# Feed-forward tail: PE turns of the last hidden tiles moved earlier, with the final two chunks unrolled on the tensor engine

A Trainium2 kernel in raw Bass, reviewed for correctness before it was run.

## The reference

~~~python
import numpy as np
import jax
import jax.numpy as jnp
def _softmax(x, axis=-1):
    return jax.nn.softmax(x, axis=axis)
def _gelu(x):
    return jax.nn.gelu(x, approximate=True)
def _silu(x):
    return jax.nn.silu(x)
def _sigmoid(x):
    return jax.nn.sigmoid(x)
def _layernorm(x, axis=-1, eps=1e-05):
    m = jnp.mean(x, axis=axis, keepdims=True)
    v = jnp.var(x, axis=axis, keepdims=True)
    return (x - m) / jnp.sqrt(v + eps)
def _scatter_add(tgt, idx, src, axis=0):
    return tgt.at[idx].add(src)
def _segment_sum(src, seg, n):
    return jax.ops.segment_sum(src, seg, n)
kernel_name = 'mk_sandwich_d1_jaxref_r8_ff4c01'
def setup_inputs(seed: int=0):
    np.random.seed(seed)
    _w = jnp.asarray
    def _L0_attn_setup():
        import jax, jax.numpy as jnp
        import numpy as np
        B, S, EMB = (2, 256, 512)
        NHEADS, KVHEADS, HEAD_D = (32, 8, 128)
        SPLITS = (NHEADS * HEAD_D, KVHEADS * HEAD_D, KVHEADS * HEAD_D)
        key = jax.random.key(seed)
        k1, k2, k3 = jax.random.split(key, 3)
        q = jax.random.normal(k1, (B, S, EMB), dtype=jnp.float32)
        w_qkv = jax.random.normal(k2, (sum(SPLITS), EMB), dtype=jnp.float32) * 0.02
        w_dense = jax.random.normal(k3, (EMB, NHEADS * HEAD_D), dtype=jnp.float32) * 0.02
        return {'q': q, 'w_qkv': w_qkv, 'w_dense': w_dense}
    _L0_attn_in = _L0_attn_setup()
    def _L0_ffn_setup():
        import jax, jax.numpy as jnp
        import numpy as np
        BS = 128
        FP8_MAX = 448.0
        def act_quant(x):
            T, K = x.shape
            xb = x.reshape(T, K // BS, BS)
            amax = jnp.max(jnp.abs(xb), axis=-1)
            scale = amax / FP8_MAX + 1e-12
            xq = (xb / scale[:, :, None]).reshape(T, K)
            return (xq, scale)
        def linear_dsv3(x, wq, w_scale):
            T, K = x.shape
            N = wq.shape[0]
            xq, xs = act_quant(x)
            xdq = (xq.reshape(T, K // BS, BS) * xs[:, :, None]).reshape(T, K)
            wdq = (wq.reshape(N // BS, BS, K // BS, BS) * w_scale[:, None, :, None]).reshape(N, K)
            return xdq @ wdq.T
        key = jax.random.key(seed)
        ks = jax.random.split(key, 4)
        DIM, INTER = (512, 1792)
        def make_qweight(k, n, m):
            w = jax.random.normal(k, (n, m), dtype=jnp.float32) * 0.02
            wb = w.reshape(n // BS, BS, m // BS, BS)
            amax = jnp.max(jnp.abs(wb), axis=(1, 3))
            scale = amax / FP8_MAX + 1e-12
            wq = (wb / scale[:, None, :, None]).reshape(n, m)
            return (wq, scale)
        x = jax.random.normal(ks[0], (2, 128, DIM), dtype=jnp.float32)
        w1, w1_scale = make_qweight(ks[1], INTER, DIM)
        w3, w3_scale = make_qweight(ks[2], INTER, DIM)
        w2, w2_scale = make_qweight(ks[3], DIM, INTER)
        return {'x': x, 'w1': w1, 'w1_scale': w1_scale, 'w3': w3, 'w3_scale': w3_scale, 'w2': w2, 'w2_scale': w2_scale}
    _L0_ffn_in = _L0_ffn_setup()
    _d = {'L0_attn_q': _L0_attn_in['q'], 'L0_attn_w_qkv': _L0_attn_in['w_qkv'], 'L0_attn_w_dense': _L0_attn_in['w_dense'], 'L0_ffn_w1': _L0_ffn_in['w1'], 'L0_ffn_w1_scale': _L0_ffn_in['w1_scale'], 'L0_ffn_w3': _L0_ffn_in['w3'], 'L0_ffn_w3_scale': _L0_ffn_in['w3_scale'], 'L0_ffn_w2': _L0_ffn_in['w2'], 'L0_ffn_w2_scale': _L0_ffn_in['w2_scale']}
    _x0 = _d['L0_attn_q']
    _d['L0_attn_q'] = jax.random.normal(jax.random.fold_in(jax.random.key(seed), 1), (1, 1024, 512), dtype=_x0.dtype)
    del _x0
    return _d
def reference(L0_attn_q, L0_attn_w_qkv, L0_attn_w_dense, L0_ffn_w1, L0_ffn_w1_scale, L0_ffn_w3, L0_ffn_w3_scale, L0_ffn_w2, L0_ffn_w2_scale):
    def _L0_attn_ref(q, w_qkv, w_dense):
        import jax, jax.numpy as jnp
        import numpy as np
        B, S, EMB = (2, 256, 512)
        NHEADS, KVHEADS, HEAD_D = (32, 8, 128)
        SPLITS = (NHEADS * HEAD_D, KVHEADS * HEAD_D, KVHEADS * HEAD_D)
        Bq, Sq, _ = q.shape
        qkv = q @ w_qkv.T
        qs, ks, vs = jnp.split(qkv, np.cumsum(SPLITS)[:-1], axis=-1)
        G = NHEADS // KVHEADS
        qh = qs.reshape(Bq, Sq, KVHEADS, G, HEAD_D)
        kh = ks.reshape(Bq, Sq, KVHEADS, HEAD_D)
        vh = vs.reshape(Bq, Sq, KVHEADS, HEAD_D)
        scale = 1.0 / jnp.sqrt(jnp.float32(HEAD_D))
        scores = jnp.einsum('bskgd,btkd->bkgst', qh, kh) * scale
        causal = jnp.tril(jnp.ones((Sq, Sq), dtype=bool))
        scores = jnp.where(causal, scores, jnp.finfo(scores.dtype).min)
        probs = jax.nn.softmax(scores, axis=-1)
        attn = jnp.einsum('bkgst,btkd->bskgd', probs, vh)
        attn = attn.reshape(Bq, Sq, NHEADS * HEAD_D)
        return attn @ w_dense.T
    def _L0_ffn_ref(x, w1, w1_scale, w3, w3_scale, w2, w2_scale):
        import jax, jax.numpy as jnp
        import numpy as np
        BS = 128
        FP8_MAX = 448.0
        def act_quant(x):
            T, K = x.shape
            xb = x.reshape(T, K // BS, BS)
            amax = jnp.max(jnp.abs(xb), axis=-1)
            scale = amax / FP8_MAX + 1e-12
            xq = (xb / scale[:, :, None]).reshape(T, K)
            return (xq, scale)
        def linear_dsv3(x, wq, w_scale):
            T, K = x.shape
            N = wq.shape[0]
            xq, xs = act_quant(x)
            xdq = (xq.reshape(T, K // BS, BS) * xs[:, :, None]).reshape(T, K)
            wdq = (wq.reshape(N // BS, BS, K // BS, BS) * w_scale[:, None, :, None]).reshape(N, K)
            return xdq @ wdq.T
        B, S, D = x.shape
        xf = x.reshape(-1, D)
        g = linear_dsv3(xf, w1, w1_scale)
        u = linear_dsv3(xf, w3, w3_scale)
        h = jax.nn.silu(g) * u
        y = linear_dsv3(h, w2, w2_scale)
        return y.reshape(B, S, D)
    x = L0_attn_q
    x = x + _layernorm(_L0_attn_ref(_layernorm(x, axis=-1), L0_attn_w_qkv, L0_attn_w_dense), axis=-1)
    x = x + _layernorm(_L0_ffn_ref(_layernorm(x, axis=-1), L0_ffn_w1, L0_ffn_w1_scale, L0_ffn_w3, L0_ffn_w3_scale, L0_ffn_w2, L0_ffn_w2_scale), axis=-1)
    return x
_drawn_inputs = setup_inputs
def setup_inputs(seed=0):
    import zlib
    import numpy as np
    out = dict(_drawn_inputs(seed))
    spreads = {}
    factors = {}
    for name, (base, spread) in spreads.items():
        noise = np.random.default_rng([zlib.crc32(name.encode()), seed]).standard_normal(out[name].shape)
        drawn = base * np.exp(spread * noise) if base else spread * noise
        out[name] = jnp.asarray(drawn.astype(out[name].dtype))
    for name, factor in factors.items():
        out[name] = (out[name] * factor).astype(out[name].dtype)
    return out
~~~

## The kernel before

This version passed the check below.

Parts that the change does not touch are left out, as marked.

~~~python
from contextlib import ExitStack
import concourse.bass as bass
from concourse import mybir
F32 = mybir.dt.float32
F32R = mybir.dt.float32r
ALU = mybir.AluOpType
ACT = mybir.ActivationFunctionType
AXX = mybir.AxisListType.X
P = 128
BANK = 512
KB = 1024
NEG = -1.0e38
EPS = 1e-5
FP8_MAX = 448.0
SCALE_FLOOR = 1e-12
def sandwich_kernel(nc, x, w_v, w_qk, w_dense, w_up, w_down, s_up, s_down, out):
    S, D = x.shape
    G, HG = w_dense.shape[0], w_dense.shape[2]
    KT = D // P
    NT = S // P
    C = w_up.shape[0]
    CW = w_up.shape[3] // 2
    CB = CW // P
    SCALE = float(P) ** -0.5
    TPB = BANK // P
    T = G * NT
    HALVES = w_qk.shape[0]
    QUADS = 2 * HALVES
    UNITS = 2 * NT
    assert D == BANK and HG == TPB and KT == 4 and G == 8 and NT == 8 and C % 2 == 1 and 2 * CW == BANK
    ORDER = [t for a in range(NT // 2) for t in (NT // 2 - 1 - a, NT - 1 - a)]
    LAST = ORDER[:NT - 2] + [ORDER[NT - 1], ORDER[NT - 2]]
    TILES = ORDER * (G - 1) + LAST
    A11, A12, A22, S1, S2, S3, S4 = range(7)
    B11, B21, T1, T2, T3, T4, B22 = range(7)
    PRODUCTS = [("P1", 0, A11, B11), ("P6", 1, S2, T2), ("P2", 0, A12, B21), ("P7", 2, S3, T3), ("P5", 3, S1, T1),
# ... lines 37 to 42 left out
    VALUES = ([(i, 0) for i in range(NT)] + [(i, 1) for i in range(NT // 2, NT)] + [(i, 1) for i in range(NT // 2)])
    def p_banks(t):
        return (TILES[t] + TPB) // TPB
    PIECES_KV = 4
    LAG, RING = 4, 4
    LAST_TURNS = 3
    SPAN = P // HG
    SWAPPED = range(3, T - NT, 2)
    SWAPS = {4: (3, 2, 1), 5: (3, 2, 1), 6: (3, 2, 1), 7: (3, 2, 1, 0)}
    POOL_LOW = {4: (), 5: (), 6: (), 7: (3,)}
# ... lines 53 to 143 left out
    ATTENTION = [item for t in range(2) for item in step_items(t)]
# ... lines 145 to 155 left out
    PE_MOVES = {("P",): 0.6, ("P", 0, 0, 0): -15.9, ("P", 0, 0, 1): -11.4, ("P", 0, 0, 2): -12.6, ("P", 0, 0, 3): -4.4,
# ... lines 157 to 168 left out
    ACT_MOVES = {("H",): -0.6, ("O",): 1.2, ("RKV",): -23.7, ("RQ",): -10.2, ("E", 0, 0): -21.6, ("E", 0, 2): -29.8,
# ... lines 170 to 179 left out
    DVE_MOVES = {("A",): 2.9, ("O",): 0.6, ("E", 0, 0): -31.4, ("E", 0, 1): -12.6, ("E", 0, 3): 8.4, ("O", 0): -4.7,
# ... lines 181 to 198 left out
    POOL_MOVES = {("D",): 7.5, ("E",): 5.5, ("HP",): -15.9, ("RKV",): 1.1, ("E", 0, 0): 0.6, ("E", 0, 1): 2.9,
# ... lines 200 to 214 left out
    TURN = {item: k for k, item in enumerate(item for item in ATTENTION if item[0] == "P")}
    T_ATT = len(TURN)
    assert T_ATT % 2 == 0
    SOFT = {item: k for k, item in enumerate([(0, u) for u in range(HG)] + [item[1:] for item in ATTENTION if item[0] == "S"])}
    assert list(SOFT)[HG:] == [item[1:] for item in ATTENTION if item[0] == "E"]
    LAST_SCORE = [max(SOFT[t, u] for u in range(HG)) for t in range(T)]
    ACT_NORMS = {("P", 59, 1, 3): [("square_y", 0), ("norm_y", 0)], ("P", 60, 0, 0): [("square_x1", 0), ("square_y", 1)],
# ... lines 222 to 231 left out
    DVE_NORMS = {("S", 60, 1): [("means", 0), ("sum_y", 0)], ("A", 58): [("sum_y", 1), ("offset_y", 0)],
# ... lines 233 to 242 left out
    POOL_NORMS = {("A", 55): [("up_0", 0)], ("E", 58, 0): [("up_0", 1)], ("E", 58, 2): [("up_0", 2)],
# ... lines 244 to 252 left out
    NORM_KINDS = {kind for table in (ACT_NORMS, DVE_NORMS, POOL_NORMS) for put in table.values() for kind, _ in put}
# ... lines 254 to 261 left out
    with ExitStack() as ctx:
# ... lines 263 to 265 left out
        def sem(name):
            return ctx.enter_context(nc.semaphore(name))
        PARTS = ("hi", "lo")
# ... lines 269 to 331 left out
        v_scr = nc.dram_tensor("v_scr", [G, P, NT, P], F32, kind="Internal").ap()
        k_scr = nc.dram_tensor("k_scr", [G, P, S], F32, kind="Internal").ap()
        q_scr = nc.dram_tensor("q_scr", [G * HG, P, S], F32, kind="Internal").ap()
        h_scr = nc.dram_tensor("h_scr", [RING, P, CW], F32, kind="Internal").ap()
        p_scr = nc.dram_tensor("p_scr", [HG, P, S], F32, kind="Internal").ap()
        psS = ctx.enter_context(nc.psum_tensor("psS", [P, 2, S], F32))
        psT = ctx.enter_context(nc.psum_tensor("psT", [P, 2, BANK], F32))
        psOY = ctx.enter_context(nc.psum_tensor("psOY", [P, 2, BANK], F32))
# ... lines 340 to 412 left out
        MASKS = 4 + HG + 2 * (HG - 1)
        FIRST_KV = {11: (0, 1), 12: (2, 3)}
        FIRST_Q = {13: 0, 14: 1}
# ... lines 416 to 554 left out
        def _(pool):
            PIECES = KT + CB
# ... lines 557 to 615 left out
            def prepare(c, slot, k):
# ... lines 617 to 623 left out
                scales = table[:, bass.ds(col, n)].unsqueeze(2).broadcast_to([P, n, P])
                step = c * (2 * PIECES) + 2 * k
                nc.gpsimd.tensor_tensor(blocks, blocks, scales, ALU.mult).then_inc(ffn_step, 1)
                pool.wait_ge(ffn_step, step + 1)
                wait_apart()
                nc.gpsimd.tensor_scalar(hi, source, 1.0, 1.0, ALU.mult, ALU.mult).then_inc(ffn_step, 1)
                pool.wait_ge(ffn_step, step + 2)
                low(lo, source, hi).then_inc(done, 1)
                if k == PIECES - 1:
                    pool.wait_ge(up_ready, c * KT + KT)
                    pool.wait_ge(down_ready, c * CB + CB)
                    pool.sem_inc(ffn_free, 1)
            def quantise_hidden(n, m):
                pool.wait_ge(h_scaled, n + 1)
                if not isinstance(n, int) or n >= RING:
                    pool.wait_ge(h_turned, n - (RING - 1))
                wait_apart()
                tile = hidden[:, m % RING, :]
                for b in range(CB):
                    to = tile[:, b * P:(b + 1) * P]
                    if not isinstance(n, int) or n < C * NT - LAST_TURNS:
                        to = tile.rearrange("p (c b x) -> p b c x", c=HG, b=CB)[:, b]
                    last = nc.gpsimd.tensor_scalar(to, columns_of(h_sb[:, m % 2, b * P:(b + 1) * P], to),
                                                   hr[:, m % 2, b:b + 1], hs[:, m % 2, b:b + 1], ALU.mult, ALU.mult)
                last.then_inc(h_ready, 1)
            def columns_of(block_, like):
                return block_ if len(like.shape) == 2 else block_.rearrange("p (c x) -> p c x", c=HG)
            def inverse_deviation(rs, var, n, squared, done):
                pool.wait_ge(squared, n + 1)
                nc.gpsimd.tensor_tensor(rs[:, n:n + 1], var[:, n:n + 1], half[:, 0:1], ALU.pow).then_inc(done, 1)
            def residual(n):
                i = LAST[n]
                pool.wait_ge(x_in[i], 32)
                pool.wait_ge(yn_ready, n + 1)
# ... lines 658 to 678 left out
            def feed_forward_chunk(c, slot, following):
                for i in range(NT):
                    quantise_hidden(c * NT + i, (0 if slot == 0 else NT) + i)
                    if following:
                        if i == 0:
# ... lines 684 to 687 left out
                        if i < PIECES:
                            prepare(c + 1, 1 - slot, i)
                    elif i >= LAG:
                        finish(i - LAG)
            def finish(s):
                if s < NT:
                    inverse_root(rstd, mv, s, stat_fin, rstd_fin)
                if s >= 1:
                    i = LAST[s - 1]
                    pool.wait_ge(z_ready, s)
                    nc.gpsimd.tensor_tensor(x1[:, i, :], x1[:, i, :], y[:, i, :], ALU.add).then_inc(fin_ready, 1)
# ... lines 699 to 722 left out
            for q in range(QUADS):
                n = q // 2 + 1
                if q % 2 == 0 and n < HALVES:
                    weight_sums(n)
                    if n == 1:
                        pool.wait_ge(tf_lo, 4)
                    else:
                        pool.wait_ge(p_full, 7 * 2 * (n - 1))
                    weight_blocks(n)
                for piece in FIRST_KV.get(q, ()):
                    restore_kv(0, piece)
                if q in FIRST_Q:
                    restore_q(FIRST_Q[q])
                if q >= QUADS - 4 + 1 and q < QUADS - 1:
                    for h in (0, 1) if q == QUADS - 3 else (2, 3):
                        split_dense(0, h)
            pool.wait_ge(p_full, 7 * (QUADS - 2))
# ... lines 740 to 746 left out
            for item in with_norms(in_order(POOL_MOVES), POOL_NORMS):
# ... lines 748 to 777 left out
                elif kind in NORM_KINDS:
                    norms(*item)
            with pool.Fori(0, (C - 3) // 2) as r:
                for e in range(2):
                    feed_forward_chunk(2 * r + 1 + e, (1 + e) % 2, True)
            feed_forward_chunk(C - 2, 1, True)
            feed_forward_chunk(C - 1, 0, False)
            for s in range(NT - LAG, NT + 0):
                finish(s)
        @block.scalar
        def _(act):
# ... lines 789 to 850 left out
            def norms(kind, n):
                i, col = LAST[n], slice(n, n + 1)
                if kind == "square_y":
                    act.wait_ge(mean_y, n + 1)
# ... lines 855 to 867 left out
            def hi_of_xn1(i):
                act.wait_ge(t_full, T_ATT + i + 1)
                nc.scalar.copy(tile_of(xn1T[0], LAST[i]),
                               psT[:, i % 2, :].rearrange("p (a b) -> p a b", b=P)).then_inc(t_hi, 1)
            def silu_gate(n, slot):
                act.wait_ge(gu_full, n + 1)
                nc.scalar.activation(g_sb[:, slot, :], psS[:, slot, 0:CW], ACT.Silu).then_inc(g_done, 1)
            def hi_of_hidden(n, m):
                act.wait_ge(h_turned, n + 1)
                if not isinstance(n, int) or n >= RING:
                    act.wait_ge(d_full, n - (RING - 1))
                nc.scalar.copy(hT[0][:, m % RING, :], hidden_turned[:, m % 2, :]).then_inc(ht_hi, 1)
            def hi_of_last(n, slot):
                act.wait_ge(ht_full, n - (C * NT - LAST_TURNS) + 1)
                nc.scalar.copy(hT[0][:, n % RING, :], psS[:, slot, BANK:BANK + CW]).then_inc(ht_hi, 1)
            def copy_down(n):
                act.wait_ge(d_full, n + 1)
                nc.scalar.copy(y[:, LAST[n], :], psOY[:, n % 2, :]).then_inc(d_done, 1)
            act.wait_ge(const_ready, 1)
            nc.scalar.copy(half[:, 1:2], half[:, 0:1])
# ... lines 888 to 910 left out
            for q in range(QUADS):
# ... lines 912 to 922 left out
                n = q // 2 + 1
                if q % 2 == 0 and n < HALVES:
                    if n == 1:
                        act.wait_ge(tf_lo, 4)
                    else:
                        act.wait_ge(p_full, 7 * 2 * (n - 1))
                    weight_blocks(n)
                    weight_sums(n)
                for piece in FIRST_KV.get(q, ()):
                    restore_kv(0, piece)
                if q in FIRST_Q:
                    restore_q(FIRST_Q[q])
            exponentials(0, 2)
            exponentials(0, 3)
            for item in with_norms(in_order(ACT_MOVES), ACT_NORMS):
                kind, *args = item
                if kind == "P":
                    hi_of_turn(item)
                elif kind in ("H", "HP"):
                    hi_of_swap(*args, swap_hi if kind == "H" else swap_hi_pool)
                elif kind == "E":
                    exponentials(*args)
                elif kind == "RKV":
                    restore_kv(*args)
                elif kind == "RQ":
                    restore_q(*args)
                elif kind == "O":
                    act.wait_ge(o_full, args[0] + 1)
                    nc.scalar.copy(by_head(oT[0]), from_units(psO)).then_inc(o_hi, 1)
                elif kind == "X":
                    hi_of_xn1(*args)
                elif kind == "GU":
                    silu_gate(args[0], args[0] % 2)
                elif kind == "TH":
                    hi_of_hidden(args[0], args[0])
                elif kind == "DN":
                    copy_down(*args)
                elif kind in NORM_KINDS:
                    norms(*item)
            with act.Fori(0, (C - 3) // 2) as r:
                for m in range(2 * NT):
                    n = (2 * NT) * r + NT + m
                    silu_gate(n, m % 2)
                    hi_of_hidden(n - LAG + 1, NT + m - LAG + 1)
            for n in range((C - 2) * NT, C * NT):
                silu_gate(n, n % 2)
                hi_of_hidden(n - LAG + 1, n - LAG + 1)
            for n in range(C * NT - LAST_TURNS, C * NT):
                hi_of_last(n, n % 2)
        @block.vector
        def _(dve):
            own = [0]
            def link(instruction):
                own[0] += 1
                instruction.then_inc(own_step, 1)
                dve.wait_ge(own_step, own[0])
            def lo_part(dst, source, hi):
                return nc.vector.tensor_tensor(dst, source, hi.bitcast(F32), ALU.subtract)
            def statistics(src, s, means, done, negmean=None):
                link(nc.vector.bn_stats(st[:, s % 2, :], src))
                link(nc.vector.bn_aggr(means[:, s, :], st[:, s % 2, :]))
                if negmean is not None:
                    nc.vector.tensor_scalar(negmean[:, s:s + 1], means[:, s, 0:1], -1.0, None, ALU.mult)
                nc.vector.tensor_scalar(means[:, s, 1:2], means[:, s, 1:2], EPS, None, ALU.add).then_inc(done, 1)
            def normalise(dst, src, means, rs, s):
                return nc.vector.tensor_scalar(dst, src, means[:, s, 0:1], rs[:, s:s + 1], ALU.subtract, ALU.mult)
            def x_statistics(i):
                dve.wait_ge(x_in[i], 16)
                link(nc.vector.bn_stats(st[:, i % 2, :], xt[:, i, :]))
                link(nc.vector.bn_aggr(mv[:, i, :], st[:, i % 2, :]))
                nc.vector.tensor_scalar(mv[:, i, 1:2], mv[:, i, 1:2], EPS, None, ALU.add).then_inc(stat_x, 1)
            def x_offset(i):
                dve.wait_ge(rstd_x, i + 1)
                nc.vector.tensor_scalar(nmean[:, i:i + 1], mv[:, i, 0:1], rstd[:, i:i + 1], -1.0, ALU.mult,
                                        ALU.mult).then_inc(offset_x, 1)
            def lo_of_x(i):
                dve.wait_ge(x_hi, i + 1)
                bank = psS[:, i % 4 // 2, i % 2 * BANK:(i % 2 + 1) * BANK]
                lo_part(x_rows(xf[1], i), bank.rearrange("p (k c) -> p k c", c=P), x_rows(xf[0], i)).then_inc(x_lo, 1)
            def values_weight(k):
                dve.wait_ge(wv_hi, k + 1)
                lo_part(wv[1][:, k, 0:BANK], raw[0][:, k, :], wv[0][:, k, 0:BANK]).then_inc(wv_lo_dve, 1)
            def activation_sum(k):
                b11, b12 = xT32[:, 0:2, 0:BANK], xT32[:, 0:2, BANK:S]
                b21, b22 = xT32[:, 2:4, 0:BANK], xT32[:, 2:4, BANK:S]
                a, b = ((b12, b11), (b22, tsum[:, 0]), (b22, b12), (tsum[:, 1], b21))[k]
                if k == 0:
# ... lines 1010 to 1020 left out
            def masked_max(t, h):
# ... lines 1022 to 1027 left out
                out, scores = whole_row(t, h)[:, 0:n], psS[:, SOFT[t, h] % 2, first:first + n]
                if swapped(t, h) and h < HG - 1:
                    dve.wait_ge(const_ready, MASKS + 3 * (HG - 1))
                    out, scores = (u.rearrange("p (c x) -> p c x", c=HG) for u in (out, scores))
# ... lines 1032 to 1055 left out
            def add_projection(t):
# ... lines 1057 to 1062 left out
                elif t < NT:
                    nc.vector.tensor_copy(tile, psY).then_inc(y_done, 1)
                else:
                    nc.vector.tensor_tensor(tile, psY, tile, ALU.add).then_inc(y_done, 1)
            def norms(kind, n):
# ... lines 1068 to 1076 left out
                elif kind == "offset_x1":
                    i = LAST[n]
                    dve.wait_ge(rstd_x1, n + 1)
                    nc.vector.tensor_scalar(xoff[:, col], xmean[:, i:i + 1], rstd1[:, col], None,
# ... lines 1081 to 1092 left out
            def tile_scales(n):
                tile, slot = y[:, LAST[n], :], n % 2
                dve.wait_ge(x1n_ready, n + 1)
                link(block_max(tile, amax[:, slot, :]))
# ... lines 1097 to 1103 left out
            def lo_of_xn1(i):
                hi, lo = (tile_of(t, LAST[i]) for t in xn1T)
                dve.wait_ge(t_hi, T_ATT + i + 1)
                lo_part(lo, psT[:, i % 2, :].rearrange("p (a b) -> p a b", b=P), hi).then_inc(t_done, 1)
            def make_hidden(n, slot):
                dve.wait_ge(g_done, n + 1)
                if not isinstance(n, int) or n >= 2:
                    dve.wait_ge(h_ready, n - 1)
                nc.vector.tensor_tensor(h_sb[:, slot, :], psS[:, slot, CW:2 * CW], g_sb[:, slot, :],
# ... lines 1113 to 1119 left out
            def turn_hidden(n, m, loads):
                dve.wait_ge(h_in[m % RING], loads)
                if not isinstance(n, int) or n >= 2:
                    dve.wait_ge(ht_done, n - 1)
                nc.vector.transpose(hidden_turned[:, m % 2, :].rearrange("p (k a q) -> p a k q", k=CB, a=HG),
                                    hidden[:, m % RING, :].rearrange("p (a k x) -> p a k x", a=HG, k=CB)
                                    ).then_inc(h_turned, 1)
            def lo_of_hidden(n, m):
                dve.wait_ge(ht_hi, n + 1)
                lo_part(hT[1][:, m % RING, :], hidden_turned[:, m % 2, :], hT[0][:, m % RING, :]).then_inc(ht_done, 1)
            def lo_of_last(n, slot):
                dve.wait_ge(ht_hi, n + 1)
                lo_part(hT[1][:, n % RING, :], psS[:, slot, BANK:BANK + CW], hT[0][:, n % RING, :]).then_inc(ht_done, 1)
            def add_down(n, s):
                dve.wait_ge(d_full, n + 1)
                tile = y[:, LAST[s], :]
                nc.vector.tensor_tensor(tile, psOY[:, s % 2, :], tile, ALU.add).then_inc(d_done, 1)
            x_statistics(0)
# ... lines 1138 to 1157 left out
            for q in range(QUADS):
                n = (q - 1) // 2 + 1
                factors = q % 2 == 1 and n < HALVES
                if factors:
                    if n >= 2:
# ... lines 1163 to 1198 left out
            for item in with_norms(in_order(DVE_MOVES), DVE_NORMS):
# ... lines 1200 to 1212 left out
                elif kind == "O":
                    dve.wait_ge(o_hi, args[0] + 1)
                    lo_part(by_head(oT[1]), from_units(psO), by_head(oT[0])).then_inc(o_done, 1)
                elif kind == "X":
                    lo_of_xn1(*args)
                    if args[0] >= NT - LAG:
                        link(nc.vector.memset(y[:, LAST[args[0]], :], 0.0))
                elif kind == "GU":
                    make_hidden(args[0], args[0] % 2)
                elif kind == "TT":
                    turn_hidden(args[0], args[0], 16 * HG * (args[0] // RING + 1))
                elif kind == "TH":
                    lo_of_hidden(*args, *args)
                elif kind in NORM_KINDS:
                    norms(*item)
            dve.wait_ge(d_done, NT - LAG)
            def feed_forward_step(n, m, loads):
                turn_hidden(n - LAG + 1, m - LAG + 1, loads)
                make_hidden(n, m % 2)
                lo_of_hidden(n - LAG + 1, m - LAG + 1)
                add_down(n - LAG, (m - LAG) % NT)
            def finish(s):
                if s < NT:
                    dve.wait_ge(d_done, (C - 1) * NT + s + 1)
                    statistics(y[:, LAST[s], :], s, mv, stat_fin)
                if s >= 1:
                    tile = y[:, LAST[s - 1], :]
                    dve.wait_ge(rstd_fin, s)
                    normalise(tile, tile, mv, rstd, s - 1).then_inc(z_ready, 1)
                if s == NT:
                    dve.wait_ge(z_ready, NT)
                    nc.vector.tensor_tensor(x1[:, LAST[s - 1], :], x1[:, LAST[s - 1], :], tile,
                                            ALU.add).then_inc(last_ready, 1)
            with dve.Fori(0, (C - 3) // 2) as r:
                for m in range(2 * NT):
                    feed_forward_step((2 * NT) * r + NT + m, NT + m, (16 * HG * 2 * NT // RING) * r + 16 * HG * ((NT + m - LAG + 1) // RING + 1))
            for m in range(2 * NT):
                n = (C - 2) * NT + m
                feed_forward_step(n, n, 16 * HG * ((n - LAG + 1) // RING + 1))
                if m - LAG >= NT:
                    finish(m - LAG - NT)
            for s in range(NT - LAG, NT):
                n = (C - 1) * NT + s
                if n < C * NT - 1:
                    lo_of_last(n + 1, (n + 1) % 2)
                add_down(n, s)
                finish(s)
            finish(NT)
        @block.tensor
        def _(pe):
            def product(dst, pieces, start=True, stop=True, resumed=False):
                terms = [t for lhs, rhs in pieces for t in split_passes(lhs, rhs)]
                for k, (a, b) in enumerate(terms):
                    last = nc.tensor.matmul(dst, a, b, start=(start and k == 0), stop=(stop and k == len(terms) - 1),
                                            skip_group_check=resumed)
                return last
            def turn_tile(bank, src):
                for m in range(KT):
                    last = nc.tensor.transpose(bank[:, m * P:(m + 1) * P], src[:, m * P:(m + 1) * P], ident[:])
                return last
            def warm(count):
                for _ in range(count):
                    nc.tensor.transpose(psS[:, 1, BANK:BANK + P], ident[:], ident[:])
            def turn_x(i):
                pe.wait_ge(xn_ready, i + 1)
                if i >= 4:
                    pe.wait_ge(x_lo, i - 3)
                turn_tile(psS[:, i % 4 // 2, i % 2 * BANK:(i % 2 + 1) * BANK], xt[:, i, :]).then_inc(x_full, 1)
            def values(u):
                i, f = VALUES[u]
                pe.wait_ge(x_lo, i + 1)
                if u >= 4:
                    pe.wait_ge(vu_done, u - 3)
                if u == NT:
                    pe.wait_ge(wv_lo_pool, 2 + KT)
                for k in range(KT):
                    if u == 0:
                        pe.wait_ge((wv_lo_pool, wv_lo_dve)[k % 2], 1 + k // 2)
                    if u == 0 and k == 2:
                        turn_x(1)
                    last = product(quad_bank[u % 4], [([x_rows(t, i)[:, k, :] for t in xf],
                                                       [t[:, k, f * BANK:(f + 1) * BANK] for t in wv])],
                                   start=(k == 0), stop=(k == KT - 1))
                last.then_inc(vu_full, 1)
            def quad(q, between):
                n, j = divmod(q, 2)
                for k, (name, bank, a, b) in enumerate(PRODUCTS):
                    if q == 0:
                        pe.wait_ge(vu_done, UNITS - 3 + bank)
                        if T1 <= b <= T4:
                            pe.wait_ge(tf_lo, b - T1 + 1)
                    if j == 0 and a >= S1:
                        pe.wait_ge(ws_lo, 4 * n + a - S1 + 1)
                    elif j == 0:
                        pe.wait_ge(wa_lo, 3 * n + a - A11 + 1)
                    if name == "P1" and q >= 1:
                        pe.wait_ge(a_done, 2 * q)
                    elif name == "P6" and q >= 1:
                        pe.wait_ge(w_done, 5 * q - 1)
                    elif name == "P2":
                        pe.wait_ge(a_done, 2 * q + 1)
                    elif name == "P7" and q >= 1:
                        pe.wait_ge(w_done, 5 * q - 3)
                    elif name == "P5" and q >= 1:
                        pe.wait_ge(w_done, 5 * q)
                    elif name == "P4":
# ... lines 1319 to 1327 left out
            def scores(t, h):
                n, e = keys_of(t, h), t // NT % 2
                if h == (swaps(t)[0] if swaps(t) else 0):
                    pe.wait_ge(q_lo, t + 1)
                    if t % NT <= 1:
# ... lines 1333 to 1337 left out
                if swapped(t, h):
                    for c, lo in ((0, BANK - n // 2), (2, BANK)):
                        m = TILES[t] if c == 2 and h < 2 else TILES[t] + 1
                        dst = psS[:, slot, lo:lo + n // 2].rearrange("p (c k x) -> p c k x", c=2, x=SPAN)[:, :, 0:m]
                        last = product(dst, [(queries, [u[:, 0:n].rearrange("p (k c x) -> p c k x", c=HG,
# ... lines 1343 to 1350 left out
            def turn_probs(item):
# ... lines 1352 to 1355 left out
                elif turn == 0:
                    pe.wait_ge(a_done, 2 * QUADS)
                else:
                    pe.wait_ge(w_done, 5 * QUADS - 1)
                if b == 0:
# ... lines 1361 to 1366 left out
            def weighted_values(t, j):
                i = TILES[t]
                if j == 0:
                    if t == 0:
                        pe.wait_ge(w_done, 5 * QUADS - 3)
                    else:
                        pe.wait_ge(o_done, t)
                    if t % NT == 0:
                        pe.wait_ge(kv_lo, (t // NT + 1) * PIECES_KV)
                if j % TPB == 0:
                    turned_here = [h for h in range(HG) if not swapped(t, h)]
                    if turned_here:
                        pe.wait_ge(t_done, TURN["P", t, j // TPB, turned_here[-1]] + 1)
                if t in SWAPPED and j == 0:
                    pe.wait_ge(swap_lo, low_count(t, False))
                    if low_count(t, True):
                        pe.wait_ge(swap_lo_pool, low_count(t, True))
                for k, (a, b) in enumerate(split_passes([u[:, j, :] for u in v[t // NT % 2]], [u[:, j, :] for u in pT_of(t)])):
                    last = nc.tensor.matmul(psO, a, b, start=(j == 0 and k == 0), stop=(j == i and k == 2))
                if j == i:
                    last.then_inc(o_full, 1)
            def output_share(t, h):
                if h == 0:
                    pe.wait_ge(o_done, t + 1)
                    if t == 0:
                        pe.wait_ge(w_done, 5 * QUADS)
                    else:
                        pe.wait_ge(y_done, t)
                    if t % NT == 0:
                        pe.wait_ge(wd_ready, (t // NT + 1) * HG)
                terms = split_passes([u[:, h * P:(h + 1) * P] for u in oT], [u[:, h, :] for u in wd[t // NT % 2]])
                for k, (a, b) in enumerate(terms):
                    last = nc.tensor.matmul(psY, a, b, start=(h == 0 and k == 0), stop=(h == HG - 1 and k == 2))
                if h == HG - 1:
                    last.then_inc(y_full, 1)
            def turn_xn1(i):
                if i >= 0:
                    pe.wait_ge(t_done, T_ATT + i - 1)
                pe.wait_ge(xn1_ready, i + 1)
                turn_tile(psT[:, i % 2, :], y[:, LAST[i], :]).then_inc(t_full, 1)
            def gate_up(n, slot, i, up):
                if not isinstance(n, int) or n >= 2:
                    pe.wait_ge(h_made, n - 1)
                product(psS[:, slot, 0:BANK], [([t[:, m, i * P:(i + 1) * P] for t in xn1T], [t[:, m, :] for t in up])
                                               for m in range(KT)]).then_inc(gu_full, 1)
            def turn_last(n, slot):
                pe.wait_ge(h_ready, n + 1)
                if n - 2 >= C * NT - LAST_TURNS:
                    pe.wait_ge(ht_done, n - 1)
                for m in range(CB):
                    last = nc.tensor.transpose(psS[:, slot, BANK + m * P:BANK + (m + 1) * P],
                                               hidden[:, n % RING, m * P:(m + 1) * P], ident[:])
                last.then_inc(ht_full, 1)
            def down(n, m, weights):
                pe.wait_ge(ht_done, n + 1)
                if not isinstance(n, int) or n >= 2:
                    pe.wait_ge(d_done, n - 1)
                product(psOY[:, m % 2, :], [([t[:, m % RING, k * P:(k + 1) * P] for t in hT],
                                             [t[:, weights * CB + k, :] for t in down_w])
                                            for k in range(CB)]).then_inc(d_full, 1)
            pe.wait_ge(const_ready, 3)
            warm(23)
            turn_x(0)
            warm(13)
            for u in range(UNITS):
                values(u)
                if u + 2 < NT:
                    turn_x(u + 2)
            for q in range(QUADS):
                if q == QUADS - 1:
                    scores(0, 0)
                    scores(0, 1)
                quad(q, (2, 3) if q == QUADS - 1 else ())
            for item in in_order(PE_MOVES):
                kind, *args = item
                if kind == "S":
                    scores(*args)
                elif kind == "P":
                    turn_probs(item)
                elif kind == "PV":
                    weighted_values(*args)
                elif kind == "Y":
                    output_share(*args)
                elif kind == "X":
                    turn_xn1(*args)
                elif kind == "GU":
                    if args == [0]:
                        pe.wait_ge(up_ready, KT)
                        pe.wait_ge(s_done, T * HG)
                    pe.wait_ge(t_done, T_ATT + args[0] + 1)
                    gate_up(args[0], args[0] % 2, LAST[args[0]], up_w[0])
                elif kind == "DN":
                    if args == [0]:
                        pe.wait_ge(down_ready, CB)
                        pe.wait_ge(y_done, T)
                    down(args[0], args[0], 0)
            with pe.Fori(0, (C - 1) // 2) as r:
                for m in range(2 * NT):
                    n = (2 * NT) * r + NT + m
                    parity = (m // NT + 1) % 2
                    if m % NT == 0:
                        pe.wait_ge(up_ready, (2 * KT) * r + (2 + m // NT) * KT)
                    gate_up(n, m % 2, LAST[m % NT], up_w[parity])
                    if m % NT == LAG:
                        pe.wait_ge(down_ready, (2 * CB) * r + (2 + m // NT) * CB)
                    down(n - LAG, NT + m - LAG, parity if m % NT >= LAG else 1 - parity)
            for n in range(C * NT - LAG, C * NT):
                if n < C * NT - 1:
                    turn_last(n + 1, (n + 1) % 2)
                down(n, n, (C - 1) % 2)
def kernel(L0_attn_q, L0_attn_w_qkv, L0_attn_w_dense, L0_ffn_w1, L0_ffn_w1_scale, L0_ffn_w3, L0_ffn_w3_scale,
           L0_ffn_w2, L0_ffn_w2_scale):
    import concourse.bacc as bacc
    import numpy as np
    from concourse.bass_utils import run_bass_kernel_spmd
    x = np.ascontiguousarray(L0_attn_q)[0]
    S, D = x.shape
    KT, G, HG, C = D // P, 8, 4, 7
    qkv, wd = np.ascontiguousarray(L0_attn_w_qkv), np.ascontiguousarray(L0_attn_w_dense)
    nq, nkv = G * HG * P, G * P
    def columns(rows):
        n = rows.shape[0]
        return rows.reshape(n, KT, P).transpose(2, 1, 0)
    w_v = columns(qkv[nq + nkv:]).reshape(P, KT, 2, G * P // 2).transpose(2, 0, 1, 3)
    q_rows, k_rows = qkv[:nq].reshape(G, HG, P, D), qkv[nq:nq + nkv].reshape(G, P, D)
    halves = [np.concatenate([k_rows[2 * m], k_rows[2 * m + 1], k_rows[G // 2 + 2 * m], k_rows[G // 2 + 2 * m + 1]])
              for m in range(2)]
    halves += [np.concatenate([q_rows[2 * r, 2 * m], q_rows[2 * r, 2 * m + 1], q_rows[2 * r + 1, 2 * m],
                               q_rows[2 * r + 1, 2 * m + 1]]) for r in range(G // 2) for m in range(2)]
    w_qk = np.stack([columns(rows) for rows in halves])
    w_dense = wd.reshape(D, G, HG, P).transpose(1, 3, 2, 0)
    w1, w3, w2 = (np.ascontiguousarray(a) for a in (L0_ffn_w1, L0_ffn_w3, L0_ffn_w2))
    F = w1.shape[0]
    CW = F // C
    CB = CW // P
    w_up = np.concatenate([a.reshape(C, CW, KT, P).transpose(0, 3, 2, 1) for a in (w1, w3)], axis=3)
    w_down = w2.reshape(D, C, CB, P).transpose(1, 3, 2, 0)
    s1, s3, s2 = (np.ascontiguousarray(a) for a in (L0_ffn_w1_scale, L0_ffn_w3_scale, L0_ffn_w2_scale))
    s_up = np.concatenate([a.reshape(C, CB, KT).transpose(0, 2, 1) for a in (s1, s3)], axis=2).reshape(1, -1)
    s_down = s2.reshape(D // P, C, CB).transpose(1, 2, 0).reshape(1, -1)
    nc = bacc.Bacc("TRN2", target_bir_lowering=False, num_devices=1, dynamic_dma_scratch_size=1024)
    arrays, args = {}, []
    for name, a in (("x", x), ("w_v", w_v), ("w_qk", w_qk), ("w_dense", w_dense), ("w_up", w_up), ("w_down", w_down),
                    ("s_up", s_up), ("s_down", s_down)):
        arrays[f"in_{name}"] = np.ascontiguousarray(a)
        args.append(nc.dram_tensor(f"in_{name}", a.shape, F32, kind="ExternalInput").ap())
    args.append(nc.dram_tensor("result", (S, D), F32, kind="ExternalOutput").ap())
    sandwich_kernel(nc, *args)
# ... lines 1515 to 1517 left out
~~~

## The change

The last three hidden tiles are turned on the tensor engine instead of through the DRAM round trip, and this change starts those turns earlier so that the final `down` products wait less. The tensor engine's loop is shortened to `(C - 3) // 2` trips and the last two chunks are unrolled through a shared `step`, which lets `turn_last` for the first of the three tiles sit between a `gate_up` and a `down`. The scalar and vector engines take the hi and lo parts of that tile at matching earlier points. The remaining two turns then run two tiles ahead of their `down` instead of one.

~~~diff
--- before.py
+++ after.py
@@ -964,11 +964,13 @@
                     n = (2 * NT) * r + NT + m
                     silu_gate(n, m % 2)
                     hi_of_hidden(n - LAG + 1, NT + m - LAG + 1)
             for n in range((C - 2) * NT, C * NT):
+                if n == C * NT - 1:
+                    hi_of_last(C * NT - LAST_TURNS, (C * NT - LAST_TURNS) % 2)
                 silu_gate(n, n % 2)
                 hi_of_hidden(n - LAG + 1, n - LAG + 1)
-            for n in range(C * NT - LAST_TURNS, C * NT):
+            for n in range(C * NT - LAST_TURNS + 1, C * NT):
                 hi_of_last(n, n % 2)
         @block.vector
         def _(dve):
             own = [0]
@@ -1248,14 +1250,16 @@
                     feed_forward_step((2 * NT) * r + NT + m, NT + m, (16 * HG * 2 * NT // RING) * r + 16 * HG * ((NT + m - LAG + 1) // RING + 1))
             for m in range(2 * NT):
                 n = (C - 2) * NT + m
                 feed_forward_step(n, n, 16 * HG * ((n - LAG + 1) // RING + 1))
+                if m == 2 * NT - 1:
+                    lo_of_last(C * NT - LAST_TURNS, (C * NT - LAST_TURNS) % 2)
                 if m - LAG >= NT:
                     finish(m - LAG - NT)
             for s in range(NT - LAG, NT):
                 n = (C - 1) * NT + s
-                if n < C * NT - 1:
-                    lo_of_last(n + 1, (n + 1) % 2)
+                if n + 2 < C * NT:
+                    lo_of_last(n + 2, n % 2)
                 add_down(n, s)
                 finish(s)
             finish(NT)
         @block.tensor
@@ -1459,21 +1463,30 @@
                     if args == [0]:
                         pe.wait_ge(down_ready, CB)
                         pe.wait_ge(y_done, T)
                     down(args[0], args[0], 0)
-            with pe.Fori(0, (C - 1) // 2) as r:
+            def step(n, m):
+                parity = (m // NT) % 2
+                gate_up(n, m % 2, LAST[m % NT], up_w[parity])
+                if isinstance(n, int) and C * NT - LAST_TURNS <= n - 1 < C * NT - 2:
+                    turn_last(n - 1, (n - 1) % 2)
+                down(n - LAG, m - LAG, parity if m % NT >= LAG else 1 - parity)
+            with pe.Fori(0, (C - 3) // 2) as r:
                 for m in range(2 * NT):
-                    n = (2 * NT) * r + NT + m
-                    parity = (m // NT + 1) % 2
                     if m % NT == 0:
                         pe.wait_ge(up_ready, (2 * KT) * r + (2 + m // NT) * KT)
-                    gate_up(n, m % 2, LAST[m % NT], up_w[parity])
                     if m % NT == LAG:
                         pe.wait_ge(down_ready, (2 * CB) * r + (2 + m // NT) * CB)
-                    down(n - LAG, NT + m - LAG, parity if m % NT >= LAG else 1 - parity)
+                    step((2 * NT) * r + NT + m, NT + m)
+            for n in range((C - 2) * NT, C * NT):
+                if n % NT == 0:
+                    pe.wait_ge(up_ready, (n // NT + 1) * KT)
+                if n % NT == LAG:
+                    pe.wait_ge(down_ready, (n // NT + 1) * CB)
+                step(n, n)
             for n in range(C * NT - LAG, C * NT):
-                if n < C * NT - 1:
-                    turn_last(n + 1, (n + 1) % 2)
+                if n + 2 < C * NT:
+                    turn_last(n + 2, n % 2)
                 down(n, n, (C - 1) % 2)
 def kernel(L0_attn_q, L0_attn_w_qkv, L0_attn_w_dense, L0_ffn_w1, L0_ffn_w1_scale, L0_ffn_w3, L0_ffn_w3_scale,
            L0_ffn_w2, L0_ffn_w2_scale):
     import concourse.bacc as bacc
~~~

## The check

The check is the build for the chip, then a run in the instruction-level simulator with its race detector on. The run must end, and the outputs must be finite and agree with the reference within bounds. The ways it can end:

A. it passes
B. a data race: two accesses to the same memory (SBUF, PSUM or DRAM) that nothing orders, a PSUM bank conflict among them
C. a semaphore race: a wait that different increments can meet, or an increment or clear that is not ordered with a wait and can change what the wait sees
D. deadlock or hang: instructions wait on each other for ever, whether the build finds the cycle, the simulator stops, or the run times out
E. NaN or inf turns up in an output or on the way
F. wrong values: finite, but they differ from the reference by more than the check allows
G. a read of memory that was never written or still holds another tile's data, or an access out of bounds
H. the build refuses the kernel: no space, an operand or instruction that the hardware rules do not allow, or a check of the builder such as low-precision accumulation
I. the chip stops the program with an error

## The review, before the run

The constants are C=7, NT=8, LAG=4, RING=4, LAST_TURNS=3 and C*NT=56. Tiles 53, 54 and 55 go through `turn_last`. Tiles up to 52 go through `turn_hidden` and `hi_of_hidden`.

**PE loop split.** The loop covers n=8..39 and the unrolled part covers 40..55, so each `gate_up` still occurs once. Calling `step` with `NT + m` gives the same parity, slot and `m - LAG` as before. The unrolled waits `(n // NT + 1) * KT` and `* CB` match the old formulas. The `down_ready` wait now precedes `gate_up`. The chunk's down weights are prepared during the previous chunk's pool work, so this closes no cycle.

**Turn positions.** In `step`, `53 <= n - 1 < 54` holds only at n=54, so `turn_last(53)` follows `gate_up(54)`. The tail loop issues 54 at n=52 and 55 at n=53. `ht_full` therefore counts 1, 2, 3 for 53, 54, 55, as `hi_of_last` expects.

**PSUM.** `turn_last` writes `psS[:, slot, BANK:BANK+CW]`, the second bank of a slot, while `gate_up` uses the first. Tile 55 reuses slot 1 and waits `ht_done >= 54`, the increment of `lo_of_last(53)`. This is safe.

**Reuse of the hT ring.** Tile 53 takes hT slot 1, last read by `down(49)` in step 53. `turn_last(53)` comes later on the in-order PE, so `ht_full >= 1` covers it. Tiles 54 and 55 follow `down(51)` and `down(52)` and are also covered.

**Deadlock.** ACT now waits for `ht_full >= 1` before `silu_gate(55)`. That needs `quantise_hidden(53)`, hence `make_hidden(53)` and the pool's `finish(0)`. These need only DVE steps up to 53, so there is no cycle.

**`ht_hi` order: the least trusted place.** Consumers wait by tile number: both `lo_of_hidden` and `lo_of_last` use `dve.wait_ge(ht_hi, n + 1)`. This is right only if ACT increments `ht_hi` in tile order. ACT's trip n=55 now runs `hi_of_last(53)`, `silu_gate(55)`, `hi_of_hidden(52)`. The counts are:

- after n=54, `hi_of_hidden(51)` leaves `ht_hi` at 52;
- `hi_of_last(53)` raises it to 53;
- `hi_of_hidden(52)` raises it to 54.

DVE keeps the old order: `feed_forward_step(55)` runs `lo_of_hidden(52)`, and `lo_of_last(53)` comes after it. `lo_of_hidden(52)` waits for 53, which `hi_of_last(53)` already supplied. It then reads `hT[0][:, 0, :]`, which `hi_of_hidden(52)` writes.

No other edge covers that pair. `make_hidden(55)` waits for `g_done >= 56`, but `silu_gate(55)` precedes `hi_of_hidden(52)` on ACT. The `h_turned` wait runs the other way, from DVE to ACT. The Trainium skill's architecture page says the engines run independently and synchronise only through semaphores, so the ACT write and the DVE read are unordered.

`down(52)` inherits the fault. It waits for `ht_done >= 53`, which `lo_of_hidden(52)` raises, so its read of `hT[0]` slot 0 is also unordered against the ACT copy.

In simulated time ACT may well finish the copy during the longer `make_hidden(55)` chain, so the values may come out right. A race detector does not depend on that timing. If the copy came late, the lo part would be formed against tile 48's hi.

`lo_of_last(53)` waits for 54, which implies both copies. `lo_of_last(54)` and `lo_of_last(55)` wait for 55 and 56, which are right.

This is not a semaphore race: only ACT increments `ht_hi`, in program order, so the increment that meets each wait is fixed. It is the wrong one for tile 52.

Shapes, dtypes and arithmetic are unchanged, and no new buffer or operand form appears.

Chances: A 4%, B 88%, C 3%, D 2%, E 0.5%, F 1.5%, G 0.5%, H 0.3%, I 0.2%.

Forecast: B

## The result

The version failed with a data race.

~~~text
RaceCondition: Single-core race (core 0)
READ(hT_hi_113) without proper synchronization with prior op WRITE(hT_hi_113) which is Activation instruction #1022, but this READ is only synchronized with Activation instructions through #1021.
Prior Instruction I-5498 : ACT TensorCopy wait:S[d_full]>=49 out=[dt.float32r@hT_hi_113_set:[[1024, 128], [1, 256]]] in=[dt.float32@hidden_turned_116_set:[[512, 128], [1, 256]]]  update:S[ht_hi]++1
Current Instruction I-9221 : DVE TensorTensor wait:S[ht_hi]>=53 out=[dt.float32r@hT_lo_114_set:[[1024, 128], [1, 256]]] in=[dt.float32@hidden_turned_116_set:[[512, 128], [1, 256]], dt.float32@hT_hi_113_set:[[1024, 128], [1, 256]]] op=AluOpType.subtract  update:S[ht_done]++1
~~~

## The repair

A later version passed the same check. Against the failing version:

~~~diff
--- before.py
+++ after.py
@@ -372,18 +372,19 @@
         t_full, t_hi, t_done = sem("t_full"), sem("t_hi"), sem("t_done")
         s_full, s_done, e_done, r_done, p_ready = (sem(n) for n in ("s_full", "s_done", "e_done", "r_done", "p_ready"))
         o_full, o_hi, o_done, y_full, y_done = (sem(n) for n in ("o_full", "o_hi", "o_done", "y_full", "y_done"))
         scaled, up_ready, down_ready = sem("scaled"), sem("up_ready"), sem("down_ready")
         gu_full, g_done, h_made, h_step, h_scaled, h_ready = (sem(n) for n in ("gu_full", "g_done", "h_made", "h_step",
                                                                               "h_scaled", "h_ready"))
         ht_full, ht_hi, ht_done, d_full, d_done = (sem(n) for n in ("ht_full", "ht_hi", "ht_done", "d_full", "d_done"))
         h_out, h_turned, h_in = [sem(f"h_out{e}") for e in range(2)], sem("h_turned"), [sem(f"h_in{e}") for e in range(RING)]
         z_ready, fin_ready, last_ready = sem("z_ready"), sem("fin_ready"), sem("last_ready")
+        mean_fin, var_fin, root_fin, offset_fin = (sem(n) for n in ("mean_fin", "var_fin", "root_fin", "offset_fin"))
         block = ctx.enter_context(nc.Block())
         def tile_of(t, i):
             return t[:, :, i * P:(i + 1) * P]
         def x_rows(t, i):
             first = 2 * B11 if i < NT // 2 else 2 * T4
             return t[:, first:first + KT, i % TPB * P:(i % TPB + 1) * P]
         def restored(e, piece):
             if piece < 2:
                 return [t[:, piece * BANK:(piece + 1) * BANK] for t in kT[e]]
@@ -684,20 +685,27 @@
                             pool.wait_ge(ffn_in, 32 * c + 64)
                             pool.wait_ge(gu_full, c * NT)
                         if i == KT:
                             pool.wait_ge(d_full, c * NT)
                         if i < PIECES:
                             prepare(c + 1, 1 - slot, i)
                     elif i >= LAG:
                         finish(i - LAG)
             def finish(s):
-                if s < NT:
-                    inverse_root(rstd, mv, s, stat_fin, rstd_fin)
+                if s == NT - 1:
+                    pool.wait_ge(stat_fin, 1)
+                    nc.gpsimd.tensor_tensor(rstd[:, s:s + 1], mv[:, s, 1:2], half[:, 0:1], ALU.pow).then_inc(rstd_fin, 1)
+                else:
+                    col = slice(s, s + 1)
+                    inverse_deviation(rstd, yvar, s, var_fin, root_fin)
+                    pool.wait_ge(root_fin, s + 1)
+                    nc.gpsimd.tensor_scalar(yoff[:, col], ymean[:, col], rstd[:, col], 1.0, ALU.mult,
+                                            ALU.mult).then_inc(offset_fin, 1)
                 if s >= 1:
                     i = LAST[s - 1]
                     pool.wait_ge(z_ready, s)
                     nc.gpsimd.tensor_tensor(x1[:, i, :], x1[:, i, :], y[:, i, :], ALU.add).then_inc(fin_ready, 1)
             nc.gpsimd.memset(half[:], -0.5).then_inc(const_ready, 1)
             nc.gpsimd.memset(ident[:], 0.0).then_inc(const_ready, 1)
             pool.wait_ge(const_ready, 2)
             nc.gpsimd.affine_select(out=ident[:], in_=ident[:], compare_op=ALU.not_equal, fill=1.0, base=0,
                                     pattern=[[-1, P]], channel_multiplier=1).then_inc(const_ready, 1)
@@ -958,25 +966,42 @@
                 elif kind == "DN":
                     copy_down(*args)
                 elif kind in NORM_KINDS:
                     norms(*item)
             with act.Fori(0, (C - 3) // 2) as r:
                 for m in range(2 * NT):
                     n = (2 * NT) * r + NT + m
                     silu_gate(n, m % 2)
                     hi_of_hidden(n - LAG + 1, NT + m - LAG + 1)
+            def square_last(s):
+                act.wait_ge(mean_fin, s + 1)
+                square(y[:, LAST[s], :], ybias[:, s:s + 1], yvar[:, s:s + 1], var_fin)
+            def norm_last(s):
+                act.wait_ge(offset_fin, s + 1)
+                nc.scalar.activation(y[:, LAST[s], :], y[:, LAST[s], :], ACT.Identity, bias=yoff[:, s:s + 1],
+                                     scale=rstd[:, s:s + 1]).then_inc(z_ready, 1)
             for n in range((C - 2) * NT, C * NT):
-                if n == C * NT - 1:
-                    hi_of_last(C * NT - LAST_TURNS, (C * NT - LAST_TURNS) % 2)
                 silu_gate(n, n % 2)
+                s = n - LAG - 1 - (C - 1) * NT
+                if s >= 0:
+                    square_last(s)
                 hi_of_hidden(n - LAG + 1, n - LAG + 1)
-            for n in range(C * NT - LAST_TURNS + 1, C * NT):
-                hi_of_last(n, n % 2)
+                if s >= 1:
+                    norm_last(s - 1)
+            hi_of_last(C * NT - 3, 1)
+            square_last(3)
+            hi_of_last(C * NT - 2, 0)
+            norm_last(2)
+            hi_of_last(C * NT - 1, 1)
+            for s in range(4, NT - 1):
+                square_last(s)
+                norm_last(s - 1)
+            norm_last(NT - 2)
         @block.vector
         def _(dve):
             own = [0]
             def link(instruction):
                 own[0] += 1
                 instruction.then_inc(own_step, 1)
                 dve.wait_ge(own_step, own[0])
             def lo_part(dst, source, hi):
                 return nc.vector.tensor_tensor(dst, source, hi.bitcast(F32), ALU.subtract)
@@ -1222,52 +1247,58 @@
                 elif kind == "GU":
                     make_hidden(args[0], args[0] % 2)
                 elif kind == "TT":
                     turn_hidden(args[0], args[0], 16 * HG * (args[0] // RING + 1))
                 elif kind == "TH":
                     lo_of_hidden(*args, *args)
                 elif kind in NORM_KINDS:
                     norms(*item)
             dve.wait_ge(d_done, NT - LAG)
-            def feed_forward_step(n, m, loads):
+            def feed_forward_step(n, m, loads, last=-1):
                 turn_hidden(n - LAG + 1, m - LAG + 1, loads)
                 make_hidden(n, m % 2)
                 lo_of_hidden(n - LAG + 1, m - LAG + 1)
-                add_down(n - LAG, (m - LAG) % NT)
-            def finish(s):
-                if s < NT:
-                    dve.wait_ge(d_done, (C - 1) * NT + s + 1)
-                    statistics(y[:, LAST[s], :], s, mv, stat_fin)
-                if s >= 1:
-                    tile = y[:, LAST[s - 1], :]
-                    dve.wait_ge(rstd_fin, s)
-                    normalise(tile, tile, mv, rstd, s - 1).then_inc(z_ready, 1)
-                if s == NT:
-                    dve.wait_ge(z_ready, NT)
-                    nc.vector.tensor_tensor(x1[:, LAST[s - 1], :], x1[:, LAST[s - 1], :], tile,
-                                            ALU.add).then_inc(last_ready, 1)
+                if last >= 0:
+                    finish(n - LAG, last)
+                else:
+                    add_down(n - LAG, (m - LAG) % NT)
+            def finish(n, s):
+                col, tile = slice(s, s + 1), y[:, LAST[s], :]
+                if s == NT - 1:
+                    add_down(n, s)
+                    dve.wait_ge(d_done, n + 1)
+                    link(nc.vector.bn_stats(st[:, 0, :], tile))
+                    link(nc.vector.bn_aggr(mv[:, s, :], st[:, 0, :]))
+                    nc.vector.tensor_scalar(mv[:, s, 1:2], mv[:, s, 1:2], EPS, None, ALU.add).then_inc(stat_fin, 1)
+                    return
+                dve.wait_ge(d_full, n + 1)
+                nc.vector.tensor_tensor_reduce(out=tile, in0=psOY[:, s % 2, :], in1=tile, scale=1.0, scalar=0.0, op0=ALU.add,
+                                               op1=ALU.add, accum_out=ysum[:, col]).then_inc(d_done, 1)
+                dve.wait_ge(d_done, n + 1)
+                nc.vector.tensor_scalar(ymean[:, col], ysum[:, col], -1.0 / D, None, ALU.mult)
+                nc.vector.tensor_scalar(ybias[:, col], ysum[:, col], -D ** -1.5, (EPS / D) ** 0.5, ALU.mult,
+                                        ALU.add).then_inc(mean_fin, 1)
             with dve.Fori(0, (C - 3) // 2) as r:
                 for m in range(2 * NT):
                     feed_forward_step((2 * NT) * r + NT + m, NT + m, (16 * HG * 2 * NT // RING) * r + 16 * HG * ((NT + m - LAG + 1) // RING + 1))
             for m in range(2 * NT):
                 n = (C - 2) * NT + m
-                feed_forward_step(n, n, 16 * HG * ((n - LAG + 1) // RING + 1))
-                if m == 2 * NT - 1:
-                    lo_of_last(C * NT - LAST_TURNS, (C * NT - LAST_TURNS) % 2)
-                if m - LAG >= NT:
-                    finish(m - LAG - NT)
+                feed_forward_step(n, n, 16 * HG * ((n - LAG + 1) // RING + 1), last=m - LAG - NT)
+            lo_of_last(C * NT - 3, 1)
             for s in range(NT - LAG, NT):
                 n = (C - 1) * NT + s
                 if n + 2 < C * NT:
                     lo_of_last(n + 2, n % 2)
-                add_down(n, s)
-                finish(s)
-            finish(NT)
+                finish(n, s)
+            tile = y[:, LAST[NT - 1], :]
+            dve.wait_ge(rstd_fin, 1)
+            link(normalise(tile, tile, mv, rstd, NT - 1))
+            nc.vector.tensor_tensor(x1[:, LAST[NT - 1], :], x1[:, LAST[NT - 1], :], tile, ALU.add).then_inc(last_ready, 1)
         @block.tensor
         def _(pe):
             def product(dst, pieces, start=True, stop=True, resumed=False):
                 terms = [t for lhs, rhs in pieces for t in split_passes(lhs, rhs)]
                 for k, (a, b) in enumerate(terms):
                     last = nc.tensor.matmul(dst, a, b, start=(start and k == 0), stop=(stop and k == len(terms) - 1),
                                             skip_group_check=resumed)
                 return last
             def turn_tile(bank, src):
~~~

## Which parts matter

Each of these was run through the same check:

- only the part of the repair at lines 381 to 381 (from `block = ctx.enter_context(nc.Block())`) of the failing version: failed with a data race, as before
- only the part of the repair at lines 1231 to 1231 (from `def feed_forward_step(n, m, loads):`) of the failing version: failed with a data race, as before
- the repair without its part at lines 693 to 694 (from `if s < NT:`) of the failing version: deadlocked ("DeadlockException: Deadlock detected! / simulate(): machine quiescent with 18 timeline(s) still parked — deadlock: /   core 0 I-1469: parked on SemWait { wait: SyncWait { sync_type: semaphore, id: 226, ant_name: Some("fin_ready"), wait_mode: sem_ge_imm, wait_value: Some(1), wait_reg: None }, receive_overhead_ns: 0 }")
- the repair without its part at lines 967 to 973 (from `for n in range((C - 2) * NT, C * NT):`) of the failing version: deadlocked ("DeadlockException: Deadlock detected! / simulate(): machine quiescent with 17 timeline(s) still parked — deadlock: /   core 0 I-1469: parked on SemWait { wait: SyncWait { sync_type: semaphore, id: 226, ant_name: Some("fin_ready"), wait_mode: sem_ge_imm, wait_value: Some(1), wait_reg: None }, receive_overhead_ns: 0 }")

## Why

The fault is an ordering error on ACT. `lo_of_hidden`, `lo_of_last` and `down` identify a tile by a count, for example `dve.wait_ge(ht_hi, n + 1)` for tile n. That holds only while ACT raises `ht_hi` in tile order.

The added lines break the order:

`if n == C * NT - 1:`
`hi_of_last(C * NT - LAST_TURNS, (C * NT - LAST_TURNS) % 2)`

With C*NT = 56 and LAG = 4, ACT's trip n=55 runs `hi_of_last(53)`, then `silu_gate(55)`, then `hi_of_hidden(52)`. Tiles 0 to 51 have left `ht_hi` at 52, so tile 53 raises it to 53 and tile 52 raises it to 54.

DVE keeps tile order. In `feed_forward_step(55)` it runs `make_hidden(55)`, then `lo_of_hidden(52)`, which waits for `ht_hi` 53. Tile 53's copy already satisfies that wait, so the read of `hT[0]` slot 0 is not ordered after tile 52's copy.

The message fits this count.

- The read is a DVE subtract with `wait:S[ht_hi]>=53`, which is n + 1 for n = 52.
- The write is an ACT copy with `wait:S[d_full]>=49`, which is `n - (RING - 1)` for n = 52.
- The read "is only synchronized with Activation instructions through #1021", and the write is #1022. That fits `make_hidden(55)`: its wait on `g_done` 56 reaches `silu_gate(55)`, the ACT instruction just before the copy. The instruction numbers themselves were not counted out.

`down(52)` inherits the gap. It waits for `ht_done` 53, which `lo_of_hidden(52)` raises, and then reads the same slot of `hT[0]`. No run reported that pair.

The cure is in the repair's ACT part at lines 967 to 973. It drops the early call from the loop and puts `hi_of_last(C * NT - 3, 1)` after it, ahead of tiles 54 and 55. Tile 52 then raises `ht_hi` to 53 and tile 53 raises it to 54, so each wait again names its own tile. This orders the read properly; it does not merely silence the check. DVE's `lo_of_last` for tile 53 already ran after `lo_of_hidden(52)`, so its place was not at fault.

The rest reworks the final layernorm and moves much of it to ACT and Pool: the new semaphores, `square_last`, `norm_last`, DVE's `tensor_tensor_reduce` and Pool's `finish`. By the code it has nothing to do with the race. The semaphores alone, and the changed `feed_forward_step` signature alone, left the race as before.

The two deadlocks show that these parts depend on one another, not that they cure the race.

- **Without lines 967 to 973:** nothing calls `square_last`, so `var_fin` is never raised. Pool's `finish(0)` comes before `quantise_hidden(53)` and before `finish(1)`, the first to raise `fin_ready`. Pool parks in `finish(0)`. ACT's `hi_of_last(53)` stands before `silu_gate(55)` and waits for the turn of tile 53, so DVE never gets past `make_hidden(55)` to the racing read.
- **Without lines 693 to 694:** nothing raises `offset_fin`. ACT's `norm_last(0)`, in trip n=54, stands before `hi_of_hidden(52)` and parks, so the copy is never reached. `z_ready` stays at 0, and so does `fin_ready`.

No run isolates the ACT reorder from the layernorm work. The smallest repair the evidence supports is to keep the failing version and move the `if n == C * NT - 1:` call below `hi_of_hidden(n - LAG + 1, n - LAG + 1)`. Marked: not run.

The tool stopped at the first race, so the runs do not show whether the failing version had others.

## On a chip

It could do harm: if ACT's copy came late, DVE would subtract tile 48's hi part from tile 52's values, and `down(52)` could use mismatched parts, giving wrong rows with nothing in the code to catch it. This rests on the code and on the Trainium skill's architecture page ("Trainium Architecture — The Big Picture"), which says that engines run in parallel and are ordered only by semaphores. Nothing shown measures the timing; the copy may well finish during `make_hidden(55)`, and then the values come out right.

## The review in hindsight

The review was right in letter and cause. The deciding step was to write out the counter's values rather than check only the totals: "`hi_of_last(53)` raises it to 53" and "`hi_of_hidden(52)` raises it to 54", set against a wait of 53 in `lo_of_hidden(52)`. The tool's `wait:S[ht_hi]>=53` and `wait:S[d_full]>=49` are exactly that pair.

It then looked for another edge that could save the read. It noted that `make_hidden(55)` waits on `g_done`, "but `silu_gate(55)` precedes `hi_of_hidden(52)` on ACT". That fits the message's "only synchronized with Activation instructions through #1021".

It also separated the letters soundly. One engine raises `ht_hi` in a fixed order, so the increment that meets the wait is never in doubt, and the fault is a data race rather than a semaphore race. It kept wrong values low, having noted that the copy may well land in time in simulation and that a race detector does not depend on that timing. No step in it is contradicted by the runs.

## What to carry to other kernels

When work is moved earlier on one engine, and other engines wait for it by `counter >= index + 1`, write out the counter after each increment in the new order and match it to every wait. A total that still adds up proves nothing: by the code the increments of `ht_hi` still add up to 56, but 53 comes from the wrong tile. Reordering the consumer in the same way is not enough while the waits still say index + 1: follow the counters that the consumer raises too, here `ht_done` and the wait in `down`. When a run without one part of a repair deadlocks, check whether it ever reached the racing access before taking that part as the cure.
